# A change to a kernel

A Trainium2 kernel in Tile for eight cores. Each change is traced through the code before it is run; then its result is given, and at the end why.

## The inputs

From the reference program:

~~~python
kernel_name = 'mk_conv_preact_d1_conv_nchw96_1f175a'
_drawn_inputs = setup_float32
def setup_float32(seed: int = 0):
    np.random.seed(seed)
    _w = jnp.asarray
    def _rec_inputs():
        import jax
        import jax.numpy as jnp
        _gk = jax.random.key(0)
        x = -0.0002221 + 1 * jax.random.normal(jax.random.fold_in(_gk, 1), (4, 96, 256, 256), jnp.float32)
        return x
    x = _rec_inputs()
    def _L0_conv_setup():
        import jax, jax.numpy as jnp
        import numpy as np
        from jax import lax
        DIM = 96
        HID = int(DIM * 2.0)
        C2 = HID * 2
        P = 8
        B, H, W = (4, 256, 256)
        def _dwconv(x, w):
            return lax.conv_general_dilated(x, w, window_strides=(1, 1), padding='SAME', feature_group_count=x.shape[1], dimension_numbers=('NCHW', 'OIHW', 'NCHW'))
        key = jax.random.key(0)
        ks = jax.random.split(key, 7)
        x = jax.random.normal(ks[0], (B, DIM, H, W), dtype=jnp.float32)
        w_in = jax.random.normal(ks[1], (C2, DIM), dtype=jnp.float32) * (1.0 / np.sqrt(DIM))
        w_dw = jax.random.normal(ks[2], (C2, 1, 3, 3), dtype=jnp.float32) * (1.0 / 3.0)
        w_dw3 = jax.random.normal(ks[3], (HID, 1, 3, 3), dtype=jnp.float32) * (1.0 / 3.0)
        w_dw5 = jax.random.normal(ks[4], (HID, 1, 5, 5), dtype=jnp.float32) * (1.0 / 5.0)
        fft_filt = jnp.ones((C2, 1, 1, P, P // 2 + 1), dtype=jnp.float32)
        w_out = jax.random.normal(ks[5], (DIM, HID), dtype=jnp.float32) * (1.0 / np.sqrt(HID))
        return {'x': x, 'w_in': w_in, 'w_dw': w_dw, 'w_dw3': w_dw3, 'w_dw5': w_dw5, 'fft_filt': fft_filt, 'w_out': w_out}
    _L0_conv_all = _L0_conv_setup()
    _L0_conv_in = {k: v for k, v in _L0_conv_all.items() if k in ('w_in', 'w_dw', 'w_dw3', 'w_dw5', 'fft_filt', 'w_out', )}
    del _L0_conv_all
    return {
        "x": x,
        "L0_conv_w_in": _L0_conv_in["w_in"],
        "L0_conv_w_dw": _L0_conv_in["w_dw"],
        "L0_conv_w_dw3": _L0_conv_in["w_dw3"],
        "L0_conv_w_dw5": _L0_conv_in["w_dw5"],
        "L0_conv_fft_filt": _L0_conv_in["fft_filt"],
        "L0_conv_w_out": _L0_conv_in["w_out"],
    }
def setup_float32(seed=0):
    import zlib
    import numpy as np
    out = dict(_drawn_inputs(seed))
    spreads = {'L0_conv_fft_filt': (1.0, 0.2)}
    factors = {}
    for name, (base, spread) in spreads.items():
        noise = np.random.default_rng([zlib.crc32(name.encode()), seed]).standard_normal(out[name].shape)
        drawn = base * np.exp(spread * noise) if base else spread * noise
        out[name] = jnp.asarray(drawn.astype(out[name].dtype))
    for name, factor in factors.items():
        out[name] = (out[name] * factor).astype(out[name].dtype)
    return out
def setup_inputs():
    return {k: jnp.asarray(v).astype(jnp.bfloat16) for k, v in setup_float32(0).items()}
~~~

## The kernel

This version passes the check below. Parts that the changes do not touch are left out, as marked.

~~~python
import ml_dtypes
import numpy as np
def dft_basis():
    F=[];G=[]
    yy,xx=np.meshgrid(np.arange(8),np.arange(8),indexing='ij')
    seen=set()
    for ky in range(8):
        for kx in range(8):
            if (ky,kx) in seen: continue
            ny,nx=(-ky)%8,(-kx)%8
            seen.add((ky,kx)); seen.add((ny,nx))
            ph=2*np.pi*(ky*yy+kx*xx)/8
            if kx<=4: a=(ky,kx)
            else: a=(ny,nx)
            row=np.zeros((8,5))
            if a[1] in (0,4):
                row[a[0],a[1]]+=.5; row[(-a[0])%8,a[1]]+=.5
            else: row[a[0],a[1]]=1
            if (ky,kx)==(ny,nx):
                F.append(np.cos(ph).ravel()/8); G.append(row.ravel())
            else:
                F.append(np.cos(ph).ravel()*np.sqrt(2)/8); G.append(row.ravel())
                F.append(np.sin(ph).ravel()*np.sqrt(2)/8); G.append(row.ravel())
    return np.array(F),np.array(G)
F,SEL=dft_basis()
Fi=F.reshape(64,8,8)
def put(T,idx,h,r,c,v=1.0):
    T[idx,h*64:h*64+64]+=v*Fi[:,r,c]
def tabs():
    W0=np.zeros((128,49,128))
    for kx in range(2):
        for a in range(8):
            for b in range(8):
                col=kx*64+a*8+b
                for dr in range(-3,4):
                    for dc in range(-3,4):
                        r=4+a+dr; c=4+b+dc-8*kx
                        if 0<=r<16 and 0<=c<8: put(W0[col],(dr+3)*7+dc+3,r//8,r%8,c)
    top=np.zeros((32,105,128)); bot=np.zeros((32,105,128)); left=np.zeros((32,105,128)); right=np.zeros((32,105,128))
    for a in range(4):
        for b in range(8):
            for sr in range(-2,3):
                for ur in range(-1,2):
                    for dc in range(-3,4):
                        idx=((sr+2)*3+ur+1)*7+dc+3
                        c=4+b+dc
                        r=a+sr+ur
                        if a+sr>=0 and r>=0: put(top[a*8+b],idx,c//8,r,c%8)
                        r=4+a+sr+ur
                        if 4+a+sr<=7 and r<=7: put(bot[a*8+b],idx,c//8,r,c%8)
    for a in range(8):
        for b in range(4):
            for sc in range(-2,3):
                for uc in range(-1,2):
                    for dr in range(-3,4):
                        idx=((sc+2)*3+uc+1)*7+dr+3
                        r=4+a+dr
                        c=b+sc+uc
                        if b+sc>=0 and c>=0: put(left[a*4+b],idx,r//8,r%8,c)
                        c=4+b+sc+uc
                        if 4+b+sc<=7 and c<=7: put(right[a*4+b],idx,r//8,r%8,c)
    cor=np.zeros((4,16,225,128))
    for q in range(4):
        bt=q//2; rt=q%2
        for a in range(4):
            for b in range(4):
                ra=a+4*bt; cb=b+4*rt
                for sr in range(-2,3):
                    for sc in range(-2,3):
                        if not(0<=ra+sr<=7 and 0<=cb+sc<=7): continue
                        for ur in range(-1,2):
                            for uc in range(-1,2):
                                r=ra+sr+ur;c=cb+sc+uc
                                if 0<=r<=7 and 0<=c<=7:
                                    put(cor[q,a*4+b],((sr+2)*5+sc+2)*9+(ur+1)*3+uc+1,bt,r,c)
    return W0,top,bot,left,right,cor
def aggs():
    A49=np.zeros((225,49));AR=np.zeros((225,105));AC=np.zeros((225,105))
    E5=np.zeros((25,225));E9=np.zeros((9,225));E3=np.zeros((9,225))
    for sr in range(-2,3):
        for sc in range(-2,3):
            for ur in range(-1,2):
                for uc in range(-1,2):
                    t=((sr+2)*5+sc+2)*9+(ur+1)*3+uc+1
                    A49[t,(sr+ur+3)*7+sc+uc+3]=1
                    AR[t,((sr+2)*3+ur+1)*7+sc+uc+3]=1
                    AC[t,((sc+2)*3+uc+1)*7+sr+ur+3]=1
                    E5[(sr+2)*5+sc+2,t]=1
                    E9[(ur+1)*3+uc+1,t]=1
                    if abs(sr)<=1 and abs(sc)<=1: E3[(sr+1)*3+sc+1,t]=1
    return A49,AR,AC,E5,E9,E3
# ... lines 92 to 99 left out
BF = mybir.dt.bfloat16
F32 = mybir.dt.float32
I32 = mybir.dt.int32
ALU = mybir.AluOpType
ACTF = mybir.ActivationFunctionType
ET = mybir.EngineType
PSUM = bass.MemoryType.PSUM
AX = mybir.AxisListType
def input_shard_spec():
    return {
        "x": (("core_a", "core_b"), None, None, None),
        "L0_conv_w_dw3": ("hbm", None, None, None),
        "L0_conv_w_dw5": ("hbm", None, None, None),
    }
def _const(nc, arr, name):
    return nc.inline_tensor(np.ascontiguousarray(arr).astype(ml_dtypes.bfloat16), name=name)
def _route(arm, rank):
    base = arm.logical - arm.logical % 8
    phys = logical_to_physical_core_id(base + rank, arm.node_id_4, trn_type="TRN2")
    return PhysicalAddress.from_phys(phys, node_id=arm.node_id_4), phys
def _mask(arm, frm, to):
    base = arm.logical - arm.logical % 8
    phys = [logical_to_physical_core_id(base + r, arm.node_id_4, trn_type="TRN2") for r in (frm, to)]
    return get_dma_mask_from_physical(*phys)
def _count(arm, frm, to):
    return bin(_mask(arm, frm, to)).count("1")
def kernel(tc, ins, outs):
# ... lines 127 to 132 left out
    pid = nc.partition_id()
    hh = pid % 2
    bq = pid // 2
    kxq = pid // 4
    pq = bq % 2
    groups = [list(range(8))]
    T0, Ttop, Tbot, Tleft, Tright, Tcor = tabs()
    A49, AR, AC, E5, E9, E3 = aggs()
# ... lines 141 to 143 left out
    c_t0 = _const(nc, T0.transpose(1, 0, 2), "c_t0")
# ... lines 145 to 150 left out
    c_fbd = _const(nc, fbd, "c_fbd")
# ... lines 152 to 156 left out
    evn = [0]
    def evac(o, i):
        evn[0] += 1
        if evn[0] % 2:
            nc.scalar.copy(o, i)
        else:
            nc.vector.tensor_copy(o, i)
    with (
        tc.tile_pool(name="keep", bufs=1) as kp,
        tc.tile_pool(name="ps", bufs=1, space=PSUM) as pp,
        tc.tile_pool(name="dram", bufs=1, space=bass.MemoryType.DRAM) as dp,
    ):
        def bank(tag="m", bufs=4):
            return pp.tile([128, 512], F32, tag=tag, bufs=bufs, name=f"ps_{tag}")
        W0 = kp.tile([128, 4, 96, 64], BF, name="W0")
        wp = kp.tile([97, 3, 64], BF, name="wp")
        WO = [kp.tile([128, 3, 96], BF, name=f"WO{i}") for i in range(2)]
        FLR = kp.tile([96, 2, 256, 5], BF, name="FLR")
        landF = dp.tile([4, 96, 2048], BF, name="landF")
        setup = contextlib.ExitStack()
        up = setup.enter_context(tc.tile_pool(name="setup", bufs=1))
        Wf = up.tile([128, 4 * 192 * 48 + 16], BF, name="Wf")
        nc.gpsimd.memset(Wf[:, 4 * 192 * 48 :], 0.0)
        ident = up.tile([128, 128], BF, name="ident")
        nc.sync.dma_start(out=ident[:], in_=c_id[:, :])
        rs = up.tile([96, 1], F32, name="rs")
        xt = up.tile([97, 2, 32, 8, 8], BF, name="xt")
        xlr = up.tile([97, 2, 256, 8], BF, name="xlr")
        nc.vector.memset(xt[96:97], 1.0)
        nc.vector.memset(xlr[96:97], 1.0)
        nmean = up.tile([96, 1], F32, name="nmean")
        with tc.tile_pool(name="stat", bufs=1) as sp:
            cols = sp.tile([128, 2, 32], F32, name="cols")
            xs = [sp.tile([128, 12, 258], BF, name=f"xs{i}") for i in range(3)]
            for t in xs:
                nc.vector.memset(t[:, :, 256:258], 1.0)
            onesf = sp.tile([128, 128], F32, name="onesf")
            nc.vector.memset(onesf[:], 1.0)
            tmp = sp.tile([128, 2, 128], F32, name="tmp")
            wi = sp.tile([96, 2, 96], BF, name="wi")
            wd = sp.tile([96, 2, 9], BF, name="wd")
            ff = sp.tile([96, 2, 40], BF, name="ff")
# ... lines 199 to 206 left out
            w3 = sp.tile([96, 9], BF, name="w3")
            nc.scalar.dma_start(out=w3[:], in_=w_dw3[:, :, :, :].rearrange("c a i j -> c (a i j)"))
            w5 = sp.tile([96, 25], BF, name="w5")
            nc.scalar.dma_start(out=w5[:], in_=w_dw5[:, :, :, :].rearrange("c a i j -> c (a i j)"))
            e5 = sp.tile([25, 225], BF, name="e5")
            nc.scalar.dma_start(out=e5[:], in_=c_e5[:, :])
            e9 = sp.tile([9, 450], BF, name="e9")
            nc.scalar.dma_start(out=e9[:], in_=c_e9[:, :])
            sl = sp.tile([40, 128], BF, name="sl")
            nc.scalar.dma_start(out=sl[:], in_=c_sel[:, :])
            ag = [sp.tile([128, 259], BF, name="ag0"), sp.tile([97, 259], BF, name="ag1")]
            for t, (t0, tn) in enumerate(((0, 128), (128, 97))):
                nc.scalar.dma_start(out=ag[t][:], in_=c_ag[t0 : t0 + tn, :])
            fb = sp.tile([128, 128], BF, name="fb")
            nc.scalar.dma_start(out=fb[:], in_=c_fbd[:, :])
            for p in range(2):
                nc.scalar.dma_start(out=wi[:, p, :], in_=w_in[bass.ds(hh * 96 + 192 * p, 96), :])
            wo = sp.tile([96, 2, 96], BF, name="wo")
            nc.scalar.dma_start(out=wo[:, 0, :], in_=w_out[:, bass.ds(hh * 96, 96)])
            nc.scalar.dma_start(out=wo[:, 1, :], in_=w_out[:, bass.ds(96 - hh * 96, 96)])
            gs = sp.tile([96, 32], BF, name="gs")
# ... lines 228 to 259 left out
            st = sp.tile([128, 64], F32, name="st")
            nc.vector.tensor_copy(st[:], ps[:, 0:64])
            stp = up.tile([128, 64], F32, name="stp")
            with tc.collective(
                replica_groups=groups, shared_outs=[stp[:]], sems=1, alternate_barrier_sems=True
            ) as cc:
                for arm in tc.SwitchCoreId([ET.Pool], n=512):
# ... lines 267 to 271 left out
                    )
                    cc.wait_inc(cc.sems[0], _count(arm, rank ^ 1, rank), acquire=[stp[:]])
            nc.vector.tensor_tensor(st[:], st[:], stp[:], ALU.add)
            sel = sp.tile([96, 2, 32], F32, name="sel")
# ... lines 276 to 281 left out
            mom = sp.tile([96, 2], F32, name="mom")
# ... lines 283 to 285 left out
            msq = sp.tile([96, 1], F32, name="msq")
            nc.vector.tensor_tensor(msq[:], nmean[:], nmean[:], ALU.mult)
            var = sp.tile([96, 1], F32, name="var")
# ... lines 289 to 292 left out
            for p in range(2):
                ps = bank()
                nc.tensor.matmul(ps[0:96, 0:96], wi[:, p, :], ident[0:96, 0:96], start=True, stop=True)
                nc.vector.tensor_scalar(
# ... lines 297 to 299 left out
                    None,
                    ALU.mult,
                )
            mz = sp.tile([96, 128], BF, name="mz")
            nc.vector.memset(mz[:], 0.0)
            nc.vector.tensor_copy(mz[:, 96:97], nmean[:])
            ps = bank()
            nc.tensor.matmul(ps[:, 0:192], mz[:], wp[0:96].rearrange("q k c -> q (k c)"), start=True, stop=True)
            nc.vector.tensor_copy(wp[96:97].rearrange("q k c -> q (k c)"), ps[96:97, 0:192])
            gfl = sp.tile([128, 2, 96], F32, name="gfl")
            gfs = sp.tile([128, 96], F32, name="gfs")
            k49 = sp.tile([49, 2, 96], BF, name="k49")
            k49s = sp.tile([49, 96], BF, name="k49s")
            kRC = [sp.tile([105, 192], BF, name=f"kRC{i}") for i in range(2)]
            bpr = [sp.tile([128, 192], BF, name="bp0"), sp.tile([97, 192], BF, name="bp1")]
            wdT = sp.tile([9, 192], BF, name="wdT")
            ffT = sp.tile([40, 192], BF, name="ffT")
            w3T = sp.tile([9, 96], BF, name="w3T")
            w5T = sp.tile([25, 96], BF, name="w5T")
# ... lines 319 to 333 left out
            nc.tensor.matmul(ps[:, 0:192], sl[:], ffT[:], start=True, stop=True)
            nc.vector.tensor_copy(gfl[:].rearrange("p a c -> p (a c)"), ps[:, 0:192])
            nc.vector.tensor_copy(gfs[:].unsqueeze(1), gfl[:, bass.ds(pq, 1), :])
            for t, (t0, tn) in enumerate(((0, 128), (128, 97))):
# ... lines 338 to 342 left out
                s3 = sp.tile([128, 192], F32, name="s3")
                nc.vector.tensor_copy(s3[0:tn, :], p3[0:tn, 0:192])
                nc.vector.tensor_tensor(bpr[t][:], p5[0:tn, 0:192], s3[0:tn, :], ALU.mult)
            for dst, a0, an in ((k49[:].rearrange("t a c -> t (a c)"), 0, 49), (kRC[0][:], 49, 105), (kRC[1][:], 154, 105)):
                ps = bank()
                for t in range(2):
                    nc.tensor.matmul(ps[0:an, 0:192], ag[t][:, a0 : a0 + an], bpr[t][:], start=t == 0, stop=t == 1)
                nc.vector.tensor_copy(dst, ps[0:an, 0:192])
            nc.vector.tensor_copy(k49s[:].unsqueeze(1), k49[:, bass.ds(pq, 1), :])
            def build(n, nch, srcs, gf, dst):
                d = bank()
                for c in range(n):
                    for m, (tab, bas) in enumerate(srcs(c)):
                        nc.tensor.matmul(
                            d[:, nch * c : nch * c + nch], tab, bas, start=m == 0, stop=m == len(srcs(c)) - 1
                        )
                dg = sp.tile([128, 512], BF, name="dg", bufs=4)
                nc.vector.tensor_tensor(
                    dg[:, 0 : n * nch].rearrange("p (o c) -> p o c", o=n),
                    d[:, 0 : n * nch].rearrange("p (o c) -> p o c", o=n),
                    gf.unsqueeze(1).to_broadcast([128, n, nch]),
                    ALU.mult,
                )
                e = bank("c1", 4)
                nc.tensor.matmul(e[:, 0 : n * nch], fb[:], dg[:, 0 : n * nch], start=True, stop=True)
                nc.scalar.copy(
                    dst.rearrange("p a c o -> p a o c"),
                    e[:, 0 : n * nch].rearrange("p (o c) -> p o c", o=n).unsqueeze(1),
                )
            for c1 in range(0, 64, 20):
                nn = min(20, 64 - c1)
                t0t = sp.tile([49, 20, 128], BF, name="t0t", bufs=2)
                nc.sync.dma_start(out=t0t[:, 0:nn], in_=c_t0[:, bass.ds(64 * kxq + c1, nn), :])
                for c0 in range(0, nn, 5):
                    n = min(5, nn - c0)
                    build(
                        n,
                        96,
                        lambda c: [(t0t[:, c0 + c, :], k49s[:])],
                        gfs[:],
                        W0[:, bass.ds(bq, 1), :, c1 + c0 : c1 + c0 + n],
                    )
            def share(buf, view):
                with tc.collective(
                    replica_groups=groups, shared_outs=[buf], sems=1, alternate_barrier_sems=True
                ) as cc:
                    for arm in tc.SwitchCoreId([ET.Pool], n=512):
                        rank = arm.logical % 8
                        tot = 0
                        for d in range(1, 4):
                            peer = (rank + 2 * d) % 8
                            pa, ph = _route(arm, peer)
                            cc.remote_dma(
                                view(rank // 2),
                                view(rank // 2),
                                remote_sem=cc.sems[0],
                                pid=pa.pnc,
                                routing_id=pa.rid,
                                dma_engine_mask=_mask(arm, rank, peer),
                            )
                            tot += _count(arm, peer, rank)
                        cc.wait_inc(cc.sems[0], tot, acquire=[buf])
            share(W0[:], lambda b: W0[:, b].rearrange("p c o -> p (c o)"))
            Wf4 = Wf[:, 0 : 4 * 192 * 48].rearrange("p (a c o) -> p a c o", a=4, c=192)
            gfl2 = gfl[:].rearrange("p a c -> p (a c)")
            for sd in range(4):
                for c1 in (0, 16, 32):
                    if c1 < 32:
                        tef = sp.tile([105, 16, 128], BF, name="tef", bufs=2)
                        nc.sync.dma_start(out=tef[:], in_=c_te[sd, :, c1 : c1 + 16, :])
                    else:
                        tcf = [sp.tile([128, 16, 128], BF, name="tcf0"), sp.tile([97, 16, 128], BF, name="tcf1")]
                        for t, (t0, tn) in enumerate(((0, 128), (128, 97))):
                            nc.sync.dma_start(out=tcf[t][:], in_=c_tc[sd, t0 : t0 + tn])
                    for c0 in range(0, 16, 2):
                        build(
                            2,
                            192,
                            lambda c: [(tef[:, c0 + c, :], kRC[sd // 2][:])]
                            if c1 < 32
                            else [(tcf[t][:, c0 + c, :], bpr[t][:]) for t in range(2)],
                            gfl2,
                            Wf4[:, sd : sd + 1, :, c1 + c0 : c1 + c0 + 2],
                        )
            for e in range(2):
                xtr = sp.tile([96, 8, 256], BF, name="xtr", bufs=1)
                nc.sync.dma_start(out=xtr[:], in_=x[0, :, 248 * e : 248 * e + 8, :])
                nc.vector.tensor_copy(xlr[0:96, e, 0, 0:1], wp[0:96, 0, 0:1])
                nc.sync.dma_start(out=xlr[0:96, e], in_=x[0, :, :, 248 * e : 248 * e + 8])
                nc.vector.tensor_copy(
                    xt[0:96, e].rearrange("p j r c -> p r j c"), xtr[:].rearrange("p r (j c) -> p r j c", c=8)
                )
            for a in range(2):
                wo4 = sp.tile([96, 3, 4, 32], BF, name="wo4")
# ... lines 437 to 448 left out
        def gate(pool, p1, p2, dst, n):
            a = pool.tile([128, 512], BF, name="ga", bufs=2)
            nc.scalar.activation(a[:, 0:n], p1[:, 0:n], ACTF.Gelu)
            nc.vector.scalar_tensor_tensor(dst, p2[:, 0:n], 0.0, a[:, 0:n], ALU.max, ALU.mult)
        def gate2(pool, p1, p2, dst, n):
            a = pool.tile([128, 496], BF, name="ga", bufs=2)
            b = pool.tile([128, 496], BF, name="gb", bufs=2)
            nc.scalar.activation(a[:], p1[:, 0:n], ACTF.Gelu)
            nc.scalar.activation(b[:], p2[:, 0:n], ACTF.Relu)
            nc.vector.tensor_tensor(dst, a[:], b[:], ALU.mult)
        with tc.tile_pool(name="frame", bufs=1) as fp:
            GF = [[fp.tile([128, 31, 32], BF, name=f"GF{i}_{k}") for k in range(3)] for i in range(2)]
            for k in range(3):
                Yf = [fp.tile([128, 64, 32], BF, name=f"Yf{i}", bufs=1) for i in range(4)]
                for sd in range(4):
                    for j0 in range(0, 31, 8):
                        nj = min(8, 31 - j0)
                        ps = bank()
                        for jj in range(nj):
                            j = j0 + jj
                            if sd < 2:
                                stt = xt[:, sd, j : j + 2].rearrange("p h r c -> p (h r c)")
                            else:
                                stt = xlr[:, sd - 2, 8 * j : 8 * j + 16, :].rearrange("p r c -> p (r c)")
                            nc.tensor.matmul(ps[:, 64 * jj : 64 * jj + 64], stt, wp[:, k, :], start=True, stop=True)
                        evac(
                            Yf[sd][:, :, j0 : j0 + nj].rearrange("p c j -> p j c"),
                            ps[:, 0 : 64 * nj].rearrange("p (j c) -> p j c", c=64),
                        )
                for i in range(2):
                    PA = fp.tile([128, 32, 31], BF, name="PA", bufs=2)
                    for g in range(2):
                        b1 = [bank("c1", 4)[:, :], bank("c1", 4)[:, :]]
                        for v in range(2):
                            for c in range(16):
                                ch = 32 * g + 16 * v + c
                                for e in range(2):
                                    o0 = ((2 * i + e) * 192 + 96 * v + 32 * k + 16 * g + c) * 48
                                    nc.tensor.matmul(
                                        b1[v][64 * e : 64 * e + 64, 31 * c : 31 * c + 31],
                                        Wf[:, o0 : o0 + 64],
                                        Yf[2 * i + e][:, ch, 0:31],
                                        start=True,
                                        stop=True,
                                    )
                        gate(fp, b1[0], b1[1], PA[:, 16 * g : 16 * g + 16, :].rearrange("p c j -> p (c j)"), 496)
                    pf = PA[:].rearrange("p c j -> p (c j)")
                    nc.vector.tensor_scalar(pf, pf, 0.0, None, ALU.max)
                    nc.vector.transpose(GF[i][k][:], PA[:].rearrange("p c j -> p j c"))
            FP = fp.tile([96, 4096], BF, name="FP")
            FR = fp.tile([96, 4096], BF, name="FR")
            FPt = FP[:, 0:2048].rearrange("p (e r w) -> p e r w", e=2, r=4)
            FPl = FP[:, 2048:4096].rearrange("p (e r c) -> p e r c", e=2, c=4)
            nc.vector.memset(FPl[:, :, 0:8, :], 0.0)
# ... lines 503 to 538 left out
            with tc.collective(
                replica_groups=groups, shared_outs=[FR[:]], sems=1, alternate_barrier_sems=True
            ) as cc:
                for arm in tc.SwitchCoreId([ET.Pool], n=512):
# ... lines 543 to 545 left out
                    cc.remote_dma(
                        FR[:], FP[:], remote_sem=cc.sems[0], pid=pa.pnc, routing_id=pa.rid, dma_engine_mask=m
                    )
                    cc.wait_inc(cc.sems[0], _count(arm, rank ^ 1, rank), acquire=[FR[:]])
            FS = fp.tile([96, 2048], BF, name="FS")
# ... lines 551 to 562 left out
            nc.vector.tensor_tensor(FS[:], FS[:], FP[:, 0:2048], ALU.add)
            nc.vector.tensor_tensor(FS[:], FS[:], FR[:, 0:2048], ALU.add)
            with tc.collective(
                replica_groups=groups, shared_outs=[landF[:]], sems=1, alternate_barrier_sems=True
            ) as cc:
                for arm in tc.SwitchCoreId([ET.Pool, ET.SP], n=512):
                    rank = arm.logical % 8
                    if rank == 0:
                        cc.wait_entry_barrier(synchronizes=[])
                        cc.wait_inc(cc.sems[0], sum(_count(arm, r, 0) for r in (2, 4, 6)), acquire=[landF[:]])
                        for b in range(4):
                            for e, r0 in ((0, 252), (1, 0)):
                                src = FS[:] if b == 0 else landF[b]
                                nc.sync.dma_start(
                                    out=out[b, :, r0 : r0 + 4, :].rearrange("c r w -> c (r w)"),
                                    in_=src[:, 1024 * e : 1024 * e + 1024],
                                )
                    elif rank % 2:
                        cc.wait_entry_barrier(synchronizes=[])
                    else:
                        pa, ph = _route(arm, 0)
                        cc.remote_dma(
                            landF[rank // 2],
                            FS[:],
                            remote_sem=cc.sems[0],
                            pid=pa.pnc,
                            routing_id=pa.rid,
# ... lines 590 to 592 left out
        with tc.tile_pool(name="main", bufs=1) as mp:
            land = [dp.tile([8, 96, 4096], BF, name=f"land{g}") for g in range(8)]
            OG = [mp.tile([128, 62, 32], BF, name=f"OG{k}") for k in range(3)]
            SG = [mp.tile([128, 62, 32], BF, name=f"SG{k}") for k in range(3)]
            RG = [mp.tile([128, 62, 32], BF, name=f"RG{k}") for k in range(3)]
            ca = mp.tile([128, 64, 32], BF, name="ca")
            cb = mp.tile([128, 32, 32], BF, name="cb")
# ... lines 600 to 602 left out
            xtile = [mp.tile([97, 32, 16, 8], BF, name=f"xm{i}") for i in range(4)]
            for t in xtile:
                nc.scalar.dma_start(out=t[96:97].rearrange("p j r c -> p (j r c)"), in_=c_one[:, :])
            def store(fi, Fg):
                s, u = fi // 2, fi % 2
                for r in range(8):
                    src = Fg[:].rearrange("c r w -> c (r w)") if r == 0 else land[fi][r]
                    r0 = 16 * (4 * s + 2 * (r % 2) + u) - 4
                    a = 8 if r0 < 0 else 0
                    nc.gpsimd.dma_start(
                        out=out[r // 2, :, r0 + a : r0 + 16, :].rearrange("c r w -> c (r w)"),
                        in_=src[:, 256 * a : 4096],
                    )
            def swap():
                with tc.collective(
                    replica_groups=groups, shared_outs=[t[:] for t in RG], sems=1, alternate_barrier_sems=True
                ) as cc:
                    for arm in tc.SwitchCoreId([ET.Pool], n=512):
                        rank = arm.logical % 8
                        pa, ph = _route(arm, rank ^ 1)
                        for k in range(3):
# ... lines 624 to 630 left out
                            )
                        cc.wait_inc(cc.sems[0], 3 * _count(arm, rank ^ 1, rank), acquire=[t[:] for t in RG])
            def collect(s, Fq):
                with tc.collective(
                    replica_groups=groups,
# ... lines 636 to 638 left out
                ) as cc:
                    for arm in tc.SwitchCoreId([ET.Pool], n=512):
# ... lines 641 to 652 left out
                        else:
                            cc.wait_entry_barrier(synchronizes=[])
                            for u in range(2):
                                cc.wait_inc(
                                    cc.sems[u],
                                    sum(_count(arm, r, 0) for r in range(1, 8)),
# ... lines 659 to 662 left out
            for s in range(4):
                for i in range(4):
# ... lines 665 to 667 left out
                    for a in range(na):
                        if s == 0:
                            xg = mp.tile([96, 16, 256], BF, name="Fg", bufs=2)
                        else:
                            xg = mp.tile([96, 4, 256], BF, name="xg", bufs=2)
# ... lines 673 to 677 left out
                for k in range(3):
                    Y = mp.tile([128, 64, 4, 32], BF, name="Y", bufs=2)
# ... lines 680 to 695 left out
                    Y2 = [mp.tile([128, 32, 4, 32], BF, name=f"Y2{g}", bufs=1) for g in range(2)]
# ... lines 697 to 704 left out
                    P = mp.tile([128, 32, 124], BF, name="P", bufs=1)
# ... lines 706 to 728 left out
                for u in range(2):
                    Fg = mp.tile([96, 16, 256], BF, name="Fg", bufs=2)
# ... lines 731 to 774 left out
~~~

## The check

Each version is built for the chip and then run in the instruction-level simulator with its race detector on. The run must end, and the outputs must be finite and agree with the reference within bounds. A version can fail by a data race, a semaphore race, a deadlock, NaN or inf, wrong values, a read of memory that it has not written, or a refusal by the build. The simulator fills memory that was never written with NaN and refuses most reads of bytes that still belong to an earlier tile. Tile gives a tile its slot at its first write; tiles of one tag take their slots in the order in which the code first writes them, while other ready work may be reordered; a deadlock over slots is found when the kernel is built.

## Change 1, to the kernel above

~~~diff
--- before.py
+++ after.py
@@ -133,8 +133,6 @@
     pid = nc.partition_id()
     hh = pid % 2
     bq = pid // 2
-    kxq = pid // 4
-    pq = bq % 2
     groups = [list(range(8))]
     T0, Ttop, Tbot, Tleft, Tright, Tcor = tabs()
     A49, AR, AC, E5, E9, E3 = aggs()
@@ -175,8 +173,14 @@
         landF = dp.tile([4, 96, 2048], BF, name="landF")
         setup = contextlib.ExitStack()
         up = setup.enter_context(tc.tile_pool(name="setup", bufs=1))
-        Wf = up.tile([128, 4 * 192 * 48 + 16], BF, name="Wf")
-        nc.gpsimd.memset(Wf[:, 4 * 192 * 48 :], 0.0)
+        Wf = up.tile([128, 4 * 48 * 48 + 16], BF, name="Wf")
+        nc.gpsimd.memset(Wf[:, 4 * 48 * 48 :], 0.0)
+        wpF = up.tile([97, 4, 2, 24], BF, name="wpF")
+        Yf = up.tile([128, 4, 4, 48, 32], BF, name="Yf")
+        k49 = up.tile([49, 2, 96], BF, name="k49")
+        gfl = up.tile([128, 2, 96], F32, name="gfl")
+        fb = up.tile([128, 128], BF, name="fb")
+        nc.scalar.dma_start(out=fb[:], in_=c_fbd[:, :])
         ident = up.tile([128, 128], BF, name="ident")
         nc.sync.dma_start(out=ident[:], in_=c_id[:, :])
         rs = up.tile([96, 1], F32, name="rs")
@@ -217,8 +221,6 @@
             ag = [sp.tile([128, 259], BF, name="ag0"), sp.tile([97, 259], BF, name="ag1")]
             for t, (t0, tn) in enumerate(((0, 128), (128, 97))):
                 nc.scalar.dma_start(out=ag[t][:], in_=c_ag[t0 : t0 + tn, :])
-            fb = sp.tile([128, 128], BF, name="fb")
-            nc.scalar.dma_start(out=fb[:], in_=c_fbd[:, :])
             for p in range(2):
                 nc.scalar.dma_start(out=wi[:, p, :], in_=w_in[bass.ds(hh * 96 + 192 * p, 96), :])
             wo = sp.tile([96, 2, 96], BF, name="wo")
@@ -300,16 +302,22 @@
                     None,
                     ALU.mult,
                 )
+                nc.vector.tensor_scalar(
+                    wpF[0:96, :, p, :], ps[0:96, 0:96].rearrange("q (b c) -> q b c", b=4), rs[:], None, ALU.mult
+                )
             mz = sp.tile([96, 128], BF, name="mz")
             nc.vector.memset(mz[:], 0.0)
             nc.vector.tensor_copy(mz[:, 96:97], nmean[:])
             ps = bank()
             nc.tensor.matmul(ps[:, 0:192], mz[:], wp[0:96].rearrange("q k c -> q (k c)"), start=True, stop=True)
+            nc.tensor.matmul(
+                ps[:, 192:384], mz[:], wpF[0:96].rearrange("q b p c -> q (b p c)"), start=True, stop=True
+            )
             nc.vector.tensor_copy(wp[96:97].rearrange("q k c -> q (k c)"), ps[96:97, 0:192])
-            gfl = sp.tile([128, 2, 96], F32, name="gfl")
-            gfs = sp.tile([128, 96], F32, name="gfs")
-            k49 = sp.tile([49, 2, 96], BF, name="k49")
-            k49s = sp.tile([49, 96], BF, name="k49s")
+            nc.vector.tensor_copy(wpF[96:97].rearrange("q b p c -> q (b p c)"), ps[96:97, 192:384])
+            gfq = sp.tile([128, 2, 24], F32, name="gfq")
+            kRCq = [sp.tile([105, 2, 24], BF, name=f"kRCq{i}") for i in range(2)]
+            bpq = [sp.tile([128, 2, 24], BF, name="bpq0"), sp.tile([97, 2, 24], BF, name="bpq1")]
             kRC = [sp.tile([105, 192], BF, name=f"kRC{i}") for i in range(2)]
             bpr = [sp.tile([128, 192], BF, name="bp0"), sp.tile([97, 192], BF, name="bp1")]
             wdT = sp.tile([9, 192], BF, name="wdT")
@@ -333,7 +341,7 @@
             ps = bank()
             nc.tensor.matmul(ps[:, 0:192], sl[:], ffT[:], start=True, stop=True)
             nc.vector.tensor_copy(gfl[:].rearrange("p a c -> p (a c)"), ps[:, 0:192])
-            nc.vector.tensor_copy(gfs[:].unsqueeze(1), gfl[:, bass.ds(pq, 1), :])
+            nc.vector.tensor_copy(gfq[:], gfl[:, :, bass.ds(24 * bq, 24)])
             for t, (t0, tn) in enumerate(((0, 128), (128, 97))):
                 p3 = bank()
                 nc.tensor.matmul(p3[0:tn, 0:192], e9[:, t0 : t0 + tn], wdT[:], start=True, stop=True)
@@ -348,15 +356,18 @@
                 for t in range(2):
                     nc.tensor.matmul(ps[0:an, 0:192], ag[t][:, a0 : a0 + an], bpr[t][:], start=t == 0, stop=t == 1)
                 nc.vector.tensor_copy(dst, ps[0:an, 0:192])
-            nc.vector.tensor_copy(k49s[:].unsqueeze(1), k49[:, bass.ds(pq, 1), :])
-            def build(n, nch, srcs, gf, dst):
+            for dst, src in ((kRCq[0], kRC[0]), (kRCq[1], kRC[1]), (bpq[0], bpr[0]), (bpq[1], bpr[1])):
+                nc.vector.tensor_copy(
+                    dst[:], src[:].rearrange("t (a c) -> t a c", a=2)[:, :, bass.ds(24 * bq, 24)]
+                )
+            def build(pool, n, nch, srcs, gf, dst):
                 d = bank()
                 for c in range(n):
                     for m, (tab, bas) in enumerate(srcs(c)):
                         nc.tensor.matmul(
                             d[:, nch * c : nch * c + nch], tab, bas, start=m == 0, stop=m == len(srcs(c)) - 1
                         )
-                dg = sp.tile([128, 512], BF, name="dg", bufs=4)
+                dg = pool.tile([128, 480], BF, name="dg", bufs=4)
                 nc.vector.tensor_tensor(
                     dg[:, 0 : n * nch].rearrange("p (o c) -> p o c", o=n),
                     d[:, 0 : n * nch].rearrange("p (o c) -> p o c", o=n),
@@ -365,46 +376,37 @@
                 )
                 e = bank("c1", 4)
                 nc.tensor.matmul(e[:, 0 : n * nch], fb[:], dg[:, 0 : n * nch], start=True, stop=True)
-                nc.scalar.copy(
-                    dst.rearrange("p a c o -> p a o c"),
-                    e[:, 0 : n * nch].rearrange("p (o c) -> p o c", o=n).unsqueeze(1),
-                )
-            for c1 in range(0, 64, 20):
-                nn = min(20, 64 - c1)
-                t0t = sp.tile([49, 20, 128], BF, name="t0t", bufs=2)
-                nc.sync.dma_start(out=t0t[:, 0:nn], in_=c_t0[:, bass.ds(64 * kxq + c1, nn), :])
-                for c0 in range(0, nn, 5):
-                    n = min(5, nn - c0)
-                    build(
-                        n,
-                        96,
-                        lambda c: [(t0t[:, c0 + c, :], k49s[:])],
-                        gfs[:],
-                        W0[:, bass.ds(bq, 1), :, c1 + c0 : c1 + c0 + n],
+                nc.scalar.copy(dst.rearrange("p c o -> p o c"), e[:, 0 : n * nch].rearrange("p (o c) -> p o c", o=n))
+            for e in range(2):
+                xtr = sp.tile([96, 8, 256], BF, name="xtr", bufs=1)
+                nc.sync.dma_start(out=xtr[:], in_=x[0, :, 248 * e : 248 * e + 8, :])
+                nc.vector.tensor_copy(xlr[0:96, e, 0, 0:1], cols[0:96, 0, 20:21])
+                nc.sync.dma_start(out=xlr[0:96, e], in_=x[0, :, :, 248 * e : 248 * e + 8])
+                nc.vector.tensor_copy(
+                    xt[0:96, e].rearrange("p j r c -> p r j c"), xtr[:].rearrange("p r (j c) -> p r j c", c=8)
+                )
+            for sd in range(4):
+                for j0 in range(0, 31, 2):
+                    nj = min(2, 31 - j0)
+                    ps = bank()
+                    for jj in range(nj):
+                        j = j0 + jj
+                        if sd < 2:
+                            stt = xt[:, sd, j : j + 2].rearrange("p h r c -> p (h r c)")
+                        else:
+                            stt = xlr[:, sd - 2, 8 * j : 8 * j + 16, :].rearrange("p r c -> p (r c)")
+                        nc.tensor.matmul(
+                            ps[:, 192 * jj : 192 * jj + 192],
+                            stt,
+                            wpF[:].rearrange("q b p c -> q (b p c)"),
+                            start=True,
+                            stop=True,
+                        )
+                    evac(
+                        Yf[:, :, sd, :, j0 : j0 + nj],
+                        ps[:, 0 : 192 * nj].rearrange("p (j b c) -> p b c j", b=4, c=48),
                     )
-            def share(buf, view):
-                with tc.collective(
-                    replica_groups=groups, shared_outs=[buf], sems=1, alternate_barrier_sems=True
-                ) as cc:
-                    for arm in tc.SwitchCoreId([ET.Pool], n=512):
-                        rank = arm.logical % 8
-                        tot = 0
-                        for d in range(1, 4):
-                            peer = (rank + 2 * d) % 8
-                            pa, ph = _route(arm, peer)
-                            cc.remote_dma(
-                                view(rank // 2),
-                                view(rank // 2),
-                                remote_sem=cc.sems[0],
-                                pid=pa.pnc,
-                                routing_id=pa.rid,
-                                dma_engine_mask=_mask(arm, rank, peer),
-                            )
-                            tot += _count(arm, peer, rank)
-                        cc.wait_inc(cc.sems[0], tot, acquire=[buf])
-            share(W0[:], lambda b: W0[:, b].rearrange("p c o -> p (c o)"))
-            Wf4 = Wf[:, 0 : 4 * 192 * 48].rearrange("p (a c o) -> p a c o", a=4, c=192)
-            gfl2 = gfl[:].rearrange("p a c -> p (a c)")
+            Wf4 = Wf[:, 0 : 4 * 48 * 48].rearrange("p (a c o) -> p a c o", a=4, c=48)
             for sd in range(4):
                 for c1 in (0, 16, 32):
                     if c1 < 32:
@@ -414,24 +416,19 @@
                         tcf = [sp.tile([128, 16, 128], BF, name="tcf0"), sp.tile([97, 16, 128], BF, name="tcf1")]
                         for t, (t0, tn) in enumerate(((0, 128), (128, 97))):
                             nc.sync.dma_start(out=tcf[t][:], in_=c_tc[sd, t0 : t0 + tn])
-                    for c0 in range(0, 16, 2):
+                    for c0 in range(0, 16, 8):
                         build(
-                            2,
-                            192,
-                            lambda c: [(tef[:, c0 + c, :], kRC[sd // 2][:])]
+                            sp,
+                            8,
+                            48,
+                            lambda c: [(tef[:, c0 + c, :], kRCq[sd // 2][:].rearrange("t a c -> t (a c)"))]
                             if c1 < 32
-                            else [(tcf[t][:, c0 + c, :], bpr[t][:]) for t in range(2)],
-                            gfl2,
-                            Wf4[:, sd : sd + 1, :, c1 + c0 : c1 + c0 + 2],
+                            else [
+                                (tcf[t][:, c0 + c, :], bpq[t][:].rearrange("t a c -> t (a c)")) for t in range(2)
+                            ],
+                            gfq[:].rearrange("p a c -> p (a c)"),
+                            Wf4[:, sd, :, c1 + c0 : c1 + c0 + 8],
                         )
-            for e in range(2):
-                xtr = sp.tile([96, 8, 256], BF, name="xtr", bufs=1)
-                nc.sync.dma_start(out=xtr[:], in_=x[0, :, 248 * e : 248 * e + 8, :])
-                nc.vector.tensor_copy(xlr[0:96, e, 0, 0:1], wp[0:96, 0, 0:1])
-                nc.sync.dma_start(out=xlr[0:96, e], in_=x[0, :, :, 248 * e : 248 * e + 8])
-                nc.vector.tensor_copy(
-                    xt[0:96, e].rearrange("p j r c -> p r j c"), xtr[:].rearrange("p r (j c) -> p r j c", c=8)
-                )
             for a in range(2):
                 wo4 = sp.tile([96, 3, 4, 32], BF, name="wo4")
                 for q in range(4):
@@ -446,10 +443,6 @@
                         stop=True,
                     )
                     nc.vector.tensor_copy(WO[a][:, cb, :], ps[:, 0:96])
-        def gate(pool, p1, p2, dst, n):
-            a = pool.tile([128, 512], BF, name="ga", bufs=2)
-            nc.scalar.activation(a[:, 0:n], p1[:, 0:n], ACTF.Gelu)
-            nc.vector.scalar_tensor_tensor(dst, p2[:, 0:n], 0.0, a[:, 0:n], ALU.max, ALU.mult)
         def gate2(pool, p1, p2, dst, n):
             a = pool.tile([128, 496], BF, name="ga", bufs=2)
             b = pool.tile([128, 496], BF, name="gb", bufs=2)
@@ -457,46 +450,100 @@
             nc.scalar.activation(b[:], p2[:, 0:n], ACTF.Relu)
             nc.vector.tensor_tensor(dst, a[:], b[:], ALU.mult)
         with tc.tile_pool(name="frame", bufs=1) as fp:
-            GF = [[fp.tile([128, 31, 32], BF, name=f"GF{i}_{k}") for k in range(3)] for i in range(2)]
-            for k in range(3):
-                Yf = [fp.tile([128, 64, 32], BF, name=f"Yf{i}", bufs=1) for i in range(4)]
-                for sd in range(4):
-                    for j0 in range(0, 31, 8):
-                        nj = min(8, 31 - j0)
-                        ps = bank()
-                        for jj in range(nj):
-                            j = j0 + jj
-                            if sd < 2:
-                                stt = xt[:, sd, j : j + 2].rearrange("p h r c -> p (h r c)")
-                            else:
-                                stt = xlr[:, sd - 2, 8 * j : 8 * j + 16, :].rearrange("p r c -> p (r c)")
-                            nc.tensor.matmul(ps[:, 64 * jj : 64 * jj + 64], stt, wp[:, k, :], start=True, stop=True)
-                        evac(
-                            Yf[sd][:, :, j0 : j0 + nj].rearrange("p c j -> p j c"),
-                            ps[:, 0 : 64 * nj].rearrange("p (j c) -> p j c", c=64),
-                        )
-                for i in range(2):
-                    PA = fp.tile([128, 32, 31], BF, name="PA", bufs=2)
-                    for g in range(2):
-                        b1 = [bank("c1", 4)[:, :], bank("c1", 4)[:, :]]
-                        for v in range(2):
-                            for c in range(16):
-                                ch = 32 * g + 16 * v + c
-                                for e in range(2):
-                                    o0 = ((2 * i + e) * 192 + 96 * v + 32 * k + 16 * g + c) * 48
-                                    nc.tensor.matmul(
-                                        b1[v][64 * e : 64 * e + 64, 31 * c : 31 * c + 31],
-                                        Wf[:, o0 : o0 + 64],
-                                        Yf[2 * i + e][:, ch, 0:31],
-                                        start=True,
-                                        stop=True,
-                                    )
-                        gate(fp, b1[0], b1[1], PA[:, 16 * g : 16 * g + 16, :].rearrange("p c j -> p (c j)"), 496)
-                    pf = PA[:].rearrange("p c j -> p (c j)")
-                    nc.vector.tensor_scalar(pf, pf, 0.0, None, ALU.max)
-                    nc.vector.transpose(GF[i][k][:], PA[:].rearrange("p c j -> p j c"))
-            FP = fp.tile([96, 4096], BF, name="FP")
-            FR = fp.tile([96, 4096], BF, name="FR")
+            YR = fp.tile([128, 4, 4, 48, 32], BF, name="YR")
+            def spread(shared, dst, src):
+                with tc.collective(
+                    replica_groups=groups, shared_outs=shared, sems=1, alternate_barrier_sems=True
+                ) as cc:
+                    for arm in tc.SwitchCoreId([ET.Pool, ET.SP], n=512):
+                        rank = arm.logical % 8
+                        tot = 0
+                        for d in range(1, 4):
+                            peer = (rank + 2 * d) % 8
+                            pa, ph = _route(arm, peer)
+                            for o, i in zip(dst(rank // 2), src(peer // 2)):
+                                cc.remote_dma(
+                                    o,
+                                    i,
+                                    remote_sem=cc.sems[0],
+                                    pid=pa.pnc,
+                                    routing_id=pa.rid,
+                                    dma_engine_mask=_mask(arm, rank, peer),
+                                )
+                                tot += _count(arm, peer, rank)
+                        for o, i in zip(dst(rank // 2), src(rank // 2)):
+                            nc.sync.dma_start(out=o, in_=i)
+                        cc.wait_inc(cc.sems[0], tot, acquire=shared)
+            spread(
+                [YR[:]],
+                lambda b: [YR[:, b].rearrange("p s c j -> p (s c j)")],
+                lambda b: [Yf[:, b].rearrange("p s c j -> p (s c j)")],
+            )
+            for kx in range(2):
+                for c1 in range(0, 64, 10):
+                    nn = min(10, 64 - c1)
+                    t0t = fp.tile([49, 10, 128], BF, name="t0t", bufs=2)
+                    nc.sync.dma_start(out=t0t[:, 0:nn], in_=c_t0[:, 64 * kx + c1 : 64 * kx + c1 + nn, :])
+                    for p in range(2):
+                        for c0 in range(0, nn, 5):
+                            n = min(5, nn - c0)
+                            build(
+                                fp,
+                                n,
+                                96,
+                                lambda c: [(t0t[:, c0 + c, :], k49[:, p, :])],
+                                gfl[:, p, :],
+                                W0[:, 2 * kx + p, :, c1 + c0 : c1 + c0 + n],
+                            )
+            Z = up.tile([128, 4, 4, 48, 32], BF, name="Yf")
+            Zf = Z[:].rearrange("p a s c j -> p (a s c j)")
+            PA = [Zf[:, 2976 * i : 2976 * i + 2976].rearrange("p (b c j) -> p b c j", b=4, c=24) for i in range(2)]
+            PF = [Zf[:, 2976 * (2 + i) : 2976 * (3 + i)].rearrange("p (c j) -> p c j", c=96) for i in range(2)]
+            GF = [
+                [
+                    Zf[:, 12000 + 992 * (3 * i + k) : 12992 + 992 * (3 * i + k)].rearrange("p (j c) -> p j c", c=32)
+                    for k in range(3)
+                ]
+                for i in range(2)
+            ]
+            FS = Zf[0:96, 18000:20048]
+            for i in range(2):
+                for g in range(6):
+                    b1 = [bank("c1", 4), bank("c1", 4)]
+                    for v in range(2):
+                        for c in range(4):
+                            ch = 24 * v + 4 * g + c
+                            for e in range(2):
+                                o0 = ((2 * i + e) * 48 + ch) * 48
+                                nc.tensor.matmul(
+                                    b1[v][64 * e : 64 * e + 64, 124 * c : 124 * c + 124],
+                                    Wf[:, o0 : o0 + 64],
+                                    YR[:, :, 2 * i + e, ch, 0:31],
+                                    start=True,
+                                    stop=True,
+                                )
+                    a = fp.tile([128, 496], BF, name="ga", bufs=2)
+                    nc.scalar.activation(a[:], b1[0][:, 0:496], ACTF.Gelu)
+                    nc.vector.scalar_tensor_tensor(
+                        PA[i][:, :, 4 * g : 4 * g + 4, :].rearrange("p b c j -> p c b j"),
+                        b1[1][:, 0:496].rearrange("p (c b j) -> p c b j", c=4, b=4),
+                        0.0,
+                        a[:].rearrange("p (c b j) -> p c b j", c=4, b=4),
+                        ALU.max,
+                        ALU.mult,
+                    )
+                pf = Zf[:, 2976 * i : 2976 * i + 2976]
+                nc.vector.tensor_scalar(pf, pf, 0.0, None, ALU.max)
+            spread(
+                [Z[:]],
+                lambda b: [Zf[:, 2976 * (2 + i) + 744 * b : 2976 * (2 + i) + 744 * b + 744] for i in range(2)],
+                lambda b: [Zf[:, 2976 * i + 744 * b : 2976 * i + 744 * b + 744] for i in range(2)],
+            )
+            for i in range(2):
+                for k in range(3):
+                    nc.vector.transpose(GF[i][k], PF[i][:, 32 * k : 32 * k + 32, :].rearrange("p c j -> p j c"))
+            FP = up.tile([97, 2, 32, 8, 8], BF, name="xt")[0:96].rearrange("p a j r c -> p (a j r c)")
+            FR = up.tile([97, 2, 256, 8], BF, name="xlr")[0:96].rearrange("p a j c -> p (a j c)")
             FPt = FP[:, 0:2048].rearrange("p (e r w) -> p e r w", e=2, r=4)
             FPl = FP[:, 2048:4096].rearrange("p (e r c) -> p e r c", e=2, c=4)
             nc.vector.memset(FPl[:, :, 0:8, :], 0.0)
@@ -537,17 +584,16 @@
                     slot, c0 = ((1, 0), (0, 252))[e] if i == 0 else ((0, 0), (1, 252))[e]
                     evac(FPt[:, slot, :, c0 : c0 + 4], ps[0:96, 0:16].rearrange("p (r c) -> p r c", c=4))
             with tc.collective(
-                replica_groups=groups, shared_outs=[FR[:]], sems=1, alternate_barrier_sems=True
+                replica_groups=groups, shared_outs=[FR], sems=1, alternate_barrier_sems=True
             ) as cc:
                 for arm in tc.SwitchCoreId([ET.Pool], n=512):
                     rank = arm.logical % 8
                     pa, ph = _route(arm, rank ^ 1)
                     m = _mask(arm, rank, rank ^ 1)
                     cc.remote_dma(
-                        FR[:], FP[:], remote_sem=cc.sems[0], pid=pa.pnc, routing_id=pa.rid, dma_engine_mask=m
+                        FR, FP, remote_sem=cc.sems[0], pid=pa.pnc, routing_id=pa.rid, dma_engine_mask=m
                     )
-                    cc.wait_inc(cc.sems[0], _count(arm, rank ^ 1, rank), acquire=[FR[:]])
-            FS = fp.tile([96, 2048], BF, name="FS")
+                    cc.wait_inc(cc.sems[0], _count(arm, rank ^ 1, rank), acquire=[FR])
             for e, r0 in ((0, 252), (1, 0)):
                 nc.sync.dma_start(
                     out=FS[:, 1024 * e : 1024 * e + 1024], in_=x[0, :, r0 : r0 + 4, :].rearrange("c r w -> c (r w)")
@@ -560,8 +606,8 @@
                     FR[:, 2048 + 1024 * e : 3072 + 1024 * e].rearrange("p (r c) -> p r c", c=4),
                     ALU.add,
                 )
-            nc.vector.tensor_tensor(FS[:], FS[:], FP[:, 0:2048], ALU.add)
-            nc.vector.tensor_tensor(FS[:], FS[:], FR[:, 0:2048], ALU.add)
+            nc.vector.tensor_tensor(FS, FS, FP[:, 0:2048], ALU.add)
+            nc.vector.tensor_tensor(FS, FS, FR[:, 0:2048], ALU.add)
             with tc.collective(
                 replica_groups=groups, shared_outs=[landF[:]], sems=1, alternate_barrier_sems=True
             ) as cc:
@@ -572,7 +618,7 @@
                         cc.wait_inc(cc.sems[0], sum(_count(arm, r, 0) for r in (2, 4, 6)), acquire=[landF[:]])
                         for b in range(4):
                             for e, r0 in ((0, 252), (1, 0)):
-                                src = FS[:] if b == 0 else landF[b]
+                                src = FS if b == 0 else landF[b]
                                 nc.sync.dma_start(
                                     out=out[b, :, r0 : r0 + 4, :].rearrange("c r w -> c (r w)"),
                                     in_=src[:, 1024 * e : 1024 * e + 1024],
@@ -583,7 +629,7 @@
                         pa, ph = _route(arm, 0)
                         cc.remote_dma(
                             landF[rank // 2],
-                            FS[:],
+                            FS,
                             remote_sem=cc.sems[0],
                             pid=pa.pnc,
                             routing_id=pa.rid,
~~~

### Trace

1. Hunks in order.
- `kxq` and `pq` are removed.
- `Wf` shrinks to 4·48·48+16 elements. `wpF`, `Yf` [128,4,4,48,32], `k49`, `gfl` and `fb` are placed in `up`.
- `wpF` rows 0:96 are written beside `wp`; row 96 comes from a second matmul into `ps[:,192:384]`.
- `gfq`, `kRCq` and `bpq` are slices at 24·bq.
- `build` takes a pool, and `dg` becomes 480 wide.
- The W0 build and `share` leave the stat pool. The `xtr`/`xlr` loads move up, with an ordering copy from `cols[0:96, 0, 20:21]`.
- The Y matmuls fill `Yf` in pairs of j. The Wf builds use 8×48.
- `gate` is removed. In the frame pool, `spread` sends Yf to YR, W0 is built locally, `Z` reuses the slot named "Yf", a second `spread` sends PA to PF, and FP/FR reuse "xt"/"xlr".
- FR, FP and FS become views.

2. Names. `kxq`, `pq`, `gfs`, `k49s`, `gfl2` and `share` have no printed use left. `k49` and `gfl` are declared in `up` before their writes. `fb` is loaded in `up` before any build. Closed for the printed lines.

3. wpF. Are both halves filled before use? The write `wpF[0:96, :, p, :]` runs for p=0 and p=1 and covers 4×24 channels each. Row 96 comes from `ps[96:97, 192:384]`. Both matmuls use `start=True` in one bank. The second clears the bits but not the data, and neither accumulates, so columns 0:192 survive. The width is 384 of 512. Closed by the `wpF[96:97]` copy.

4. Wf builds. For c=7 the output is d[:,336:384], inside one bank. With two sources, m=0 starts and m=1 follows on the same columns before the next c starts, so no open sum is cut. The destination covers o = c1+c0..+8: 0..8, 8..16, …, 40..48, for every sd. The last stationary read is o0 = 191·48 = 9168 up to 9232, and the tile holds 9216+16 with the tail zeroed by the memset. Closed.

5. W0. Slot bq formerly held kx=bq//2 and p=bq%2; now it is `W0[:, 2 * kx + p, ...]`, the same mapping. c1 runs 0,10,…,60. The last has nn=4 and n=4, giving o 60..64. 5·96=480 fits `dg` and a bank. Each lambda is called inside `build` before its variables move on. Closed.

6. The ordering copy reads `cols[0:96, 0, 20:21]`. The writers of `cols` are in lines left out, so whether column 20 is written cannot be decided here. The copied value is overwritten by the following load of all of `xlr[0:96, e]`.

7. Exchange indices. Rank r sends `Yf[:, peer//2]` to `YR[:, r//2]`, so the receiver gets image r//2 with its own 24-channel block. Peers are r+2, r+4 and r+6, of the same parity, so hh agrees. Rank 0 sends to 2, 4 and 6 and counts the same three senders; rank 3 uses 5, 7 and 1. The own block goes by `nc.sync.dma_start`, before `cc.wait_inc(..., acquire=shared)`. In the second exchange each peer contributes two transfers and `tot` counts both. Closed on counts.

8. Which bytes does the first exchange read? The view is `Yf[:, b].rearrange("p s c j -> p (s c j)")`: 4·48·32 = 6144 elements per partition, all 32 positions of j. Are all 32 written?
The only writer is `evac(Yf[:, :, sd, :, j0 : j0 + nj], ...)` under `for j0 in range(0, 31, 2)` with `nj = min(2, 31 - j0)`.
First trip: j 0,1. Middle trip, j0=14: j 14,15. Last trip, j0=30: nj=1, so j 30 only.
Position j=31 is never written for any b, sd or c: 4·48 = 192 elements per partition in each block sent. There is no memset of `Yf`.
The old frame code never read that position of its own `Yf`, since its only read was `Yf[2 * i + e][:, ch, 0:31]`. Here the remote transfer and the local SP DMA both read it. The finding stands: a DMA source contains memory never written.

9. Does something else make those bytes valid? `Yf` is the first tile printed under its name, in a pool open since the start, and its slot has no earlier tile. The later `Z` takes that slot only afterwards. The matmuls read `YR[:, :, 2 * i + e, ch, 0:31]`, so the stale position does not reach arithmetic and the values would not be hurt. The read itself happens on every core, in the first `spread`, on every schedule. The check names a read of unwritten memory as a failure.

10. Frame matmuls. Output columns 124c..124c+124, last 496. The moving shape is 4×31 and the output partitions start at 0 and 64. Two `e` matmuls in one bank use different quadrants. The gate reorders (c b j) into PA with three free dims and takes one tensor from PSUM. g=5 writes channels 20..24, so PA is full: 4·24·31 = 2976. Closed.

11. Z map. PA 0..5952, PF 5952..11904, GF 12000..17952, FS 18000..20048, size 24576: disjoint. PF blocks of 744 at 744·b fill channels 24b..24b+24 as "(c j)". Each block is written by one sender or by the local DMA, and PA, the source, is full (step 10), so here all sent bytes are written. The channel order 32k+… agrees with the old 32k+16g+c.

12. Reuse of the Yf slot. Could PA overwrite bytes a send still reads? `Z` is first written after both last uses of `Yf` in program order, and Tile's release depends on all accessors. How a remote send's source completion is tracked is not in the printed lines, so nothing is concluded from it.

13. FP and FR. `xt` and `xlr` have their last readers in the Y matmuls, long before. The printed writers of FP are unchanged, with lines 503 to 538 left out. FR is received whole. FS is loaded whole before the adds. Closed as far as printed.

14. Space, in bytes per partition. `keep` is about 55,808, `up` about 86,100, and `frame` 49,152+5,120+3,840+1,984 = 60,096, in all about 202,000. The old frame phase comes to about 201,300, so growth is small. The Trainium skill's SBUF page gives about 208 KiB usable, about 212,900. What the left-out lines add cannot be totalled.

15. Weighing. Indices, counts, bank widths and views close. One fault is certain on every schedule: the first `spread` copies j=31 of `Yf`, which the loop ending at j=30 never writes. It is met before any output. The residual chance of passing is that a plain copy of such bytes, never used in arithmetic, is tolerated. The forecast is a refused read of unwritten memory in the first exchange.

Verdict before the run: it reads memory that it has not written, or goes out of bounds (chance of passing: 29 in 100).

### Result

The version was refused by the build.

~~~text
AssertionError: scalar_tensor_tensor: out lowers to [[24576, 128], [31, 4], [744, 4], [1, 31]], which has 3 free dimensions of more than one element; the compiler back end takes at most two besides the partition dimension (contiguous dimensions merge: slice or rearrange the operand so that they do, or issue one scalar_tensor_tensor per outer index) (the compiler back end: "ScalarTensorTensor instruction requires 2D or 3D inputs")
~~~

## Trying a fix

The message concerns the output of the new scalar_tensor_tensor. `[24576, 128]` is the partition dimension of `Z`. The free dimensions of `PA[i][:, :, 4 * g : 4 * g + 4, :]`, viewed as "p c b j", are c with step 31, b with step 744 = 24·31, and j with step 1. Neither 4·31 = 124 against 744 nor the swapped order lets any pair merge, so three remain where two are allowed. The change set this off by giving `PA` an image dimension. A repair that keeps `scalar_tensor_tensor` must cover the same 496 elements with at most two free dimensions per instruction. One instruction per c does that and leaves both the matmul order and the 744-element blocks of the exchange alone. No other printed scalar_tensor_tensor has this form. The patch also writes j=31, the separate fault of step 8.

~~~diff
--- before.py
+++ after.py
@@ -178,4 +178,5 @@
         wpF = up.tile([97, 4, 2, 24], BF, name="wpF")
         Yf = up.tile([128, 4, 4, 48, 32], BF, name="Yf")
+        nc.vector.memset(Yf[:].rearrange("p b s c j -> p (b s c) j")[:, :, 31:32], 0.0)
         k49 = up.tile([49, 2, 96], BF, name="k49")
         gfl = up.tile([128, 2, 96], F32, name="gfl")
@@ -525,12 +526,13 @@
                     a = fp.tile([128, 496], BF, name="ga", bufs=2)
                     nc.scalar.activation(a[:], b1[0][:, 0:496], ACTF.Gelu)
-                    nc.vector.scalar_tensor_tensor(
-                        PA[i][:, :, 4 * g : 4 * g + 4, :].rearrange("p b c j -> p c b j"),
-                        b1[1][:, 0:496].rearrange("p (c b j) -> p c b j", c=4, b=4),
-                        0.0,
-                        a[:].rearrange("p (c b j) -> p c b j", c=4, b=4),
-                        ALU.max,
-                        ALU.mult,
-                    )
+                    for c in range(4):
+                        nc.vector.scalar_tensor_tensor(
+                            PA[i][:, :, 4 * g + c, :],
+                            b1[1][:, 124 * c : 124 * c + 124].rearrange("p (b j) -> p b j", b=4),
+                            0.0,
+                            a[:, 124 * c : 124 * c + 124].rearrange("p (b j) -> p b j", b=4),
+                            ALU.max,
+                            ALU.mult,
+                        )
                 pf = Zf[:, 2976 * i : 2976 * i + 2976]
                 nc.vector.tensor_scalar(pf, pf, 0.0, None, ALU.max)
~~~

Each output now has free dimensions 4 by 31 with steps 744 and 1, and both inputs are 124 adjacent elements. Four instructions for each of six g still fill all 24 channels. The memset writes 768 elements per partition at step 32, bytes that no evac touches, so both copies of `Yf` read written memory. No tile grows. What remains is the space of the left-out lines, column 20 of `cols`, and the reuse of one slot across two exchanges; a pass is more likely than not. Chance of passing: 64 in 100.

The patched version passed the check.

The run confirms that the two hunks together build and pass; the patched version was not run on a chip. The sentence before the run that the swapped order lets no pair merge is false for the output: in the order b, c, j its c (step 31) and j (31 elements) merge to a run of 124. The two inputs, laid out as (c b j), would then have the three free dimensions instead, so a reorder alone does not repair the instruction. Splitting by c cures the refusal and keeps both exchanges. It gives up one gate instruction per g for four, 48 in place of 12. The split could also run over b. No run tested the `memset` of j=31 alone, so it is not proven that the check needs it.

## Why change 1 failed

The rule that decides the case is the message's own: a `scalar_tensor_tensor` operand takes at most two free dimensions of more than one element besides the partition dimension, counted after contiguous ones merge. Both inputs merge to one run of 496; only `out` broke the rule.

The kernel before the change was protected by a flat destination, `PA[:, 16 * g : 16 * g + 16, :].rearrange("p c j -> p (c j)")`.

On a chip. The build refuses this version, so no program exists and nothing reaches a chip.

On a chip. The build refuses this version, so no program exists and nothing reaches a chip.

The trace in hindsight. Step 10 went wrong. It wrote "The gate reorders (c b j) into PA with three free dims and takes one tensor from PSUM" and ended "Closed". The dimension count was right, but its legality for `scalar_tensor_tensor` was assumed without a rule. The old `gate` had passed a flat `(c j)` destination, so the operand's shape was new and called for a check.

Step 15 repeated the error when it said that the views close, and it took a fault of the run for the first one met, though a refusal by the build comes before any run.

Step 8's arithmetic stands: `for j0 in range(0, 31, 2)` ends at j=30, and the first `spread` sends 32 positions. Whether the check would have refused this was not tested. The patched version writes j=31 with a `memset` of `Yf`, so every sent position is written.

Step 14's "about 86,100" for `up` recounts to 86,312 bytes before padding with `stp` and the two [96, 1] columns; its total of about 202,000 still holds.

To carry over. When a change gives any operand of a `scalar_tensor_tensor`, input or output, a new view, write out the step and count of each free dimension, merge only the contiguous ones, and compare what is left with the two that the message allows. Check this before faults that only a run can meet.
